# A change to a kernel

A Trainium2 kernel in raw Bass. Each change is traced through the code before it is run; then its result is given, and at the end why.

## The inputs

From the reference program:

~~~python
kernel_name = 'mk_seq_preln_d1_jaxref_r8_b5dda9'
_drawn_inputs = setup_inputs
def setup_inputs(seed: int=0):
    np.random.seed(seed)
    _w = jnp.asarray
    def _L0_attn_setup():
        import jax, jax.numpy as jnp
        import numpy as np
        B, S, D = (2, 256, 256)
        H = 16
        HD = D // H
        key = jax.random.key(seed)
        k1, k2, k3, k4, k5 = jax.random.split(key, 5)
        x = jax.random.normal(k1, (B, S, D), dtype=jnp.bfloat16)
        W_qkv = (jax.random.normal(k2, (D, 3 * D), dtype=jnp.float32) * (1.0 / np.sqrt(D))).astype(jnp.bfloat16)
        b_qkv = (jax.random.normal(k3, (3 * D,), dtype=jnp.float32) * 0.02).astype(jnp.bfloat16)
        W_out = (jax.random.normal(k4, (D, D), dtype=jnp.float32) * (1.0 / np.sqrt(D))).astype(jnp.bfloat16)
        b_out = (jax.random.normal(k5, (D,), dtype=jnp.float32) * 0.02).astype(jnp.bfloat16)
        return {'x': x, 'W_qkv': W_qkv, 'b_qkv': b_qkv, 'W_out': W_out, 'b_out': b_out}
    _L0_attn_in = _L0_attn_setup()
    def _L0_ffn_setup():
        import jax, jax.numpy as jnp
        import numpy as np
        DIM = 256
        HID = 704
        ZERO_POINT = 128.0
        def _qlinear(x, wq, scale):
            W = (wq.astype(jnp.float32) - ZERO_POINT) * scale[:, None]
            return jnp.einsum('bsd,hd->bsh', x, W)
        key = jax.random.key(seed)
        ks = jax.random.split(key, 7)
        B, S = (4, 256)
        sg = jax.random.uniform(ks[1], (HID,)) * (0.02 / np.sqrt(DIM)) + 0.0001
        su = jax.random.uniform(ks[3], (HID,)) * (0.02 / np.sqrt(DIM)) + 0.0001
        sd = jax.random.uniform(ks[5], (DIM,)) * (0.02 / np.sqrt(HID)) + 0.0001
        return {'x': jax.random.normal(ks[0], (B, S, DIM), dtype=jnp.float32), 'wq_gate': jax.random.randint(ks[2], (HID, DIM), 0, 32, dtype=jnp.int32), 's_gate': sg, 'wq_up': jax.random.randint(ks[4], (HID, DIM), 0, 32, dtype=jnp.int32), 's_up': su, 'wq_down': jax.random.randint(ks[6], (DIM, HID), 0, 32, dtype=jnp.int32), 's_down': sd}
    _L0_ffn_in = _L0_ffn_setup()
    _d = {'L0_attn_x': _L0_attn_in['x'], 'L0_attn_W_qkv': _L0_attn_in['W_qkv'], 'L0_attn_b_qkv': _L0_attn_in['b_qkv'], 'L0_attn_W_out': _L0_attn_in['W_out'], 'L0_attn_b_out': _L0_attn_in['b_out'], 'L0_ffn_wq_gate': _L0_ffn_in['wq_gate'], 'L0_ffn_s_gate': _L0_ffn_in['s_gate'], 'L0_ffn_wq_up': _L0_ffn_in['wq_up'], 'L0_ffn_s_up': _L0_ffn_in['s_up'], 'L0_ffn_wq_down': _L0_ffn_in['wq_down'], 'L0_ffn_s_down': _L0_ffn_in['s_down']}
    _x0 = _d['L0_attn_x']
    _d['L0_attn_x'] = jax.random.normal(jax.random.fold_in(jax.random.key(seed), 1), (4, 512, 256), dtype=_x0.dtype)
    del _x0
    return _d
def setup_inputs(seed=0):
    import zlib
    import numpy as np
    out = dict(_drawn_inputs(seed))
    spreads = {}
    factors = {'L0_attn_b_out': 2.936, 'L0_ffn_s_gate': 8.0, 'L0_ffn_s_up': 8.0, 'L0_ffn_s_down': 8.0}
    for name, (base, spread) in spreads.items():
        noise = np.random.default_rng([zlib.crc32(name.encode()), seed]).standard_normal(out[name].shape)
        drawn = base * np.exp(spread * noise) if base else spread * noise
        out[name] = jnp.asarray(drawn.astype(out[name].dtype))
    for name, factor in factors.items():
        out[name] = (out[name] * factor).astype(out[name].dtype)
    return out
~~~

## The kernel

This version passes the check below.

~~~python
import concourse.bass as bass
from concourse import mybir
from contextlib import ExitStack
def preln_attention_ffn(nc, x, w_qkv, b_qk, b_v, w_out, b_out, wq_gate, wq_up, wq_down, s_gate, s_gate_rest,
                        s_up, s_up_rest, s_down, out):
    f32, bf16, i32 = mybir.dt.float32, mybir.dt.bfloat16, mybir.dt.int32
    ALU, ACT, AX = mybir.AluOpType, mybir.ActivationFunctionType, mybir.AxisListType
    B, S, D = x.shape
    H = 16
    HD = D // H
    HID = wq_gate.shape[1]
    P = 128
    KT = D // P
    QT = S // P
    GH = 4
    G = H // GH
    U = G * QT
    HT = (HID + P - 1) // P
    HP = [min(P, HID - P * i) for i in range(HT)]
    ZERO_POINT = 128.0
    EPS = 1e-5
    SCALE = float(HD) ** -0.5
    MASKED = -1.0e30
    FOLD = 16
    PARTS = 3
    HALVES = [[(0, 4, 4)], [(0, 4, 2)], [(0, 2, 1), (2, 2, 1)], [(0, 2, 1), (2, 2, 1)]]
    FIRST_HALF = [0, 1, 2, 4]
    NGH = 6
    NH = G * NGH
    RING = 2
    AHEAD = 2 * QT
    COLS = [GH * P * (qt + 1) for qt in range(QT)]
    COL0 = [sum(COLS[:qt]) for qt in range(QT)]
    XQ = 4
    QK = (("K0", 1, 0, 2, D), ("Q0", 0, 0, 0, 0), ("K1", 1, 1, 3, D + P), ("Q1", 0, 1, 1, P))
    PJ = 1 + len(QK) + 2
    MIX_USES = ["OT", "W0", "W1", "FT"]
    KEY_LOADS = 16 * GH
    FFN_LOADS = 16 * 9
    ATTN_LOADS = 16 * 4
    LAG_MAX = 1
    LAG_EXP = 2
    LAG_SUM = 4
    LAG_SCALE = 5
    LAG_TRANSPOSE = 5
    LAG_PV = 7
    LAG = 8
    START = 12
    AT = {"OT": 11, "W0": 12, "W1": 12, "norm2": 13, "FT": 13, "silu0": 4, "silu1": 10, "y0": 12, "y1": 15,
          "whole": 0, "hi": 1, "mid": 4, "lo": 8, "down": 9}
    OWN_GATE_AT = {14: (0,), 15: (1,)}
    OWN_GATES = sum(len(steps) for steps in OWN_GATE_AT.values())
    GATE_AT = {0: (2,), 1: (3,), 2: (4,), 3: (5,), 4: (6,), 5: (7,), 6: (8,), 7: (9,), 8: (10,), 9: (11,)}
    DOWN_AT = {6: (0,), 7: (1,), 8: (2,), 9: (3,), 10: (4,), 11: (5,), 12: (6,), 13: (7,), 14: (8, 9), 15: (10, 11)}
    KEYS_AT = {0: (0,), 1: (1,), 3: (2,), 5: (3,)}
    SUBTRACT_BY_POOL = ((3,), (3,), (3,), (3,))
    DIVIDE_BY_POOL = ((), (), (), ())
    HALF = S // 2
    HQ = QT // 2
    TAIL_BANKS = 4
    def use(b, name):
        return len(MIX_USES) * b + MIX_USES.index(name)
    with ExitStack() as ctx:
        def sb(name, shape, dt):
            return ctx.enter_context(nc.sbuf_tensor(name, shape, dt))
        def pb(name, shape, dt):
            return ctx.enter_context(nc.psum_tensor(name, shape, dt))
        def sem(name):
            return ctx.enter_context(nc.semaphore(name))
        x_sb = sb("x_sb", [P, B * QT, D], bf16)
        xn = sb("xn", [P, B * QT, D], bf16)
        wqkv = sb("wqkv", [P, KT, 3 * D], bf16)
        wout = sb("wout", [P, KT, D], bf16)
        bias_qk = sb("bias_qk", [P, 4], bf16)
        bias_v = sb("bias_v", [P, D], bf16)
        bias_out = sb("bias_out", [P, D], bf16)
        sdown = sb("sdown", [P, D], f32)
        sgate = sb("sgate", [P, HT], f32)
        sup = sb("sup", [P, HT], f32)
        ident = sb("ident", [P, P], bf16)
        mask = sb("mask", [P, GH, P], bf16)
        half = sb("half", [P, QT], f32)
        stats = sb("stats", [P, QT, 6], f32)
        meanvar = sb("meanvar", [P, QT, 2], f32)
        mean_r = sb("mean_r", [P, QT], bf16)
        var_r = sb("var_r", [P, QT], bf16)
        veps = sb("veps", [P, QT], bf16)
        dev = sb("dev", [P, QT], bf16)
        rdev = sb("rdev", [P, QT], f32)
        centred = sb("centred", [P, QT, D], bf16)
        xnT = sb("xnT", [P, KT, S], bf16)
        x1T = sb("x1T", [P, KT, S], bf16)
        q_dense = sb("q_dense", [P, 2, B * S], bf16)
        k_dense = sb("k_dense", [P, 2, B * S], bf16)
        k_alone = sb("k_alone", [P, H, S], bf16)
        v_all = sb("v_all", [P, B * QT, D], bf16)
        probs = sb("probs", [P, 2, sum(COLS)], bf16)
        probsT = sb("probsT", [P, sum(COLS) // P, P], bf16)
        top = sb("top", [P, AHEAD, GH], bf16)
        total = sb("total", [P, AHEAD, GH], bf16)
        rtotal = sb("rtotal", [P, AHEAD, GH], f32)
        o_all = sb("o_all", [P, B * QT, D], bf16)
        oT = sb("oT", [P, KT, S], bf16)
        p_sb = sb("p_sb", [P, QT, D], bf16)
        wg_i = sb("wg_i", [P, KT, HID], i32)
        wu_i = sb("wu_i", [P, KT, HID], i32)
        wd_i = sb("wd_i", [P, HT, D], i32)
        wg = sb("wg", [P, PARTS, KT, HID], bf16)
        wu = sb("wu", [P, PARTS, KT, HID], bf16)
        wg_f = wg_i[:, :, :].bitcast(f32)
        wu_f = wu_i[:, :, :].bitcast(f32)
        wd = wd_i[:, :, :].bitcast(f32)
        gate = sb("gate", [P, 2, HT, HALF], f32)
        up = sb("up", [P, 2, HT, HALF], f32)
        y_out = sb("y_out", [P, B * QT, D], f32)
        ps_s = pb("ps_s", [P, RING, 2, S], f32)
        ps_o = pb("ps_o", [P, S], f32)
        ps_x = pb("ps_x", [P, S], f32)
        ps_g = pb("ps_g", [P, 2, HALF], f32)
        ps_y = pb("ps_y", [P, HQ, D], f32)
        ps_t = ps_x[:, :].bitcast(bf16)
        in_x0 = sem("in_x0")
        in_x = sem("in_x")
        in_w = sem("in_w")
        in_attn = sem("in_attn")
        in_ffn = sem("in_ffn")
        in_keys = [sem(f"in_keys{g}") for g in range(G)]
        blank = sem("blank")
        consts = sem("consts")
        zeroed = sem("zeroed")
        spare = sem("spare")
        ln_stat = sem("ln_stat")
        ln_var = sem("ln_var")
        ln_round = sem("ln_round")
        ln_eps = sem("ln_eps")
        ln_dev = sem("ln_dev")
        ln_recip = sem("ln_recip")
        ln_centred = sem("ln_centred")
        ln_done = sem("ln_done")
        proj_ready = sem("proj_ready")
        proj_read = sem("proj_read")
        x_ready = sem("x_ready")
        x_read = sem("x_read")
        v_ready = sem("v_ready")
        qk_ready = sem("qk_ready")
        scores_ready = sem("scores_ready")
        scores_out = sem("scores_out")
        top_done = sem("top_done")
        diff_ready = sem("diff_ready")
        pool_diff_ready = sem("pool_diff_ready")
        exp_done = sem("exp_done")
        total_done = sem("total_done")
        recip_done = sem("recip_done")
        probs_ready = sem("probs_ready")
        pool_probs_ready = sem("pool_probs_ready")
        in_probsT = [sem(f"in_probsT{i}") for i in range(XQ)]
        unit_done = sem("unit_done")
        o_out = sem("o_out")
        p_biased = sem("p_biased")
        x1_ready = sem("x1_ready")
        w_whole = sem("w_whole")
        w_rest = sem("w_rest")
        wd_whole = sem("wd_whole")
        gu_ready = sem("gu_ready")
        gu_read = sem("gu_read")
        silu_done = sem("silu_done")
        hid_ready = sem("hid_ready")
        y_ready = sem("y_ready")
        y_read = sem("y_read")
        y_done = sem("y_done")
        stored = sem("stored")
        passed = sem("passed")
        def wait(eng, sem, value):
            if not isinstance(value, int) or value > 0:
                eng.wait_ge(sem, value)
        def wait_apart(eng, sem, value):
            if not isinstance(value, int) or value > 0:
                eng.wait_ge(sem, value)
                eng.sem_inc(passed, 1)
        def in_turns(eng, turn, beside, before=lambda *_: None):
            def place(b, t):
                def at(back):
                    i = t - back
                    if isinstance(b, int) and ((b == 0 and i < 0) or (b == B - 1 and i >= U)):
                        return None
                    return b + i // U, i % U
                return at
            for t in range(START):
                turn(place(0, t))
            for w in range(U):
                before(0, w, False)
                turn(place(0, START + w))
                beside(0, w, False)
            with eng.Fori(1, B - 1) as b:
                for w in range(U):
                    before(b, w, True)
                    turn(place(b, START + w))
                    beside(b, w, True)
            for w in range(U):
                before(B - 1, w, True)
                turn(place(B - 1, START + w))
                beside(B - 1, w, True)
        def shared(b, u):
            per_batch = [bool(DIVIDE_BY_POOL[v % QT]) for v in range(U)]
            return sum(per_batch) * b + sum(per_batch[:u + 1])
        def unit_cols(u):
            qt = u % QT
            return probs[:, (u // QT) % 2, COL0[qt]:COL0[qt] + COLS[qt]]
        def unit_heads(u):
            return unit_cols(u).rearrange("p (h k) -> p h k", h=GH)
        def tile_of(buf, b, t):
            return buf[:, bass.ds(QT * b + t, 1), :].rearrange("p a d -> p (a d)")
        proj_banks = [ps_x[:, :]] + [ps_s[:, j // 2, j % 2, :] for j in range(len(QK))] + [
            ps_g[:, :, :].rearrange("p j s -> p (j s)"), ps_y[:, :, :].rearrange("p q d -> p (q d)")]
        def gate_up_bank(n, tail):
            m = (n - OWN_GATES + 1) % TAIL_BANKS if tail else 0
            if m == 0:
                return ps_g[:, :, :]
            return ps_s[:, (m - 1) // 2, (m - 1) % 2, :].rearrange("p (j s) -> p j s", j=2)
        block = ctx.enter_context(nc.Block())
        @block.sync
        def _(sp):
            def load_keys(b, g):
                t, r = divmod(g * GH * HD, P)
                wait_apart(sp, qk_ready, 4 * b + 2 * t + 1)
                for j in range(GH):
                    rows = slice(r + HD * j, r + HD * (j + 1))
                    sp.dma_start(k_alone[rows, GH * g + j, :],
                                 k_dense[rows, t, bass.ds(S * b, S)]).then_inc(in_keys[g], 16)
            def transpose_probs(b, u):
                qt = u % QT
                c = COL0[qt] // P
                wait_apart(sp, unit_done, U * b + u + 1 - XQ + AHEAD)
                wait_apart(sp, probs_ready, U * b + u + 1)
                if DIVIDE_BY_POOL[qt]:
                    wait_apart(sp, pool_probs_ready, shared(b, u))
                sp.dma_start_transpose(out=probsT[:, c:c + COLS[qt] // P, :],
                                       in_=unit_cols(u)).then_inc(in_probsT[u % XQ], 16)
            ov = out.rearrange("b (t p) d -> p b t d", p=P)
            def store(b, i):
                wait_apart(sp, y_done, 2 * b + i + 1)
                sp.dma_start(ov[:, bass.ds(b, 1), HQ * i:HQ * (i + 1), :].rearrange("p a t d -> p (a t) d"),
                             y_out[:, bass.ds(QT * b + HQ * i, HQ), :]).then_inc(stored, 16)
            def attention_turn(at):
                if at(LAG_TRANSPOSE):
                    transpose_probs(*at(LAG_TRANSPOSE))
            def beside(b, w, ffn):
                if not isinstance(b, int) or b < B - 1:
                    for g in KEYS_AT.get(w, ()):
                        wait_apart(sp, scores_ready, NH * b + NGH * (g + 1))
                        load_keys(b + 1, g)
                for i in range(2):
                    if ffn and w == min(AT[f"y{i}"] + 1, U - 1):
                        store(b - 1, i)
            xv = x.rearrange("b (t p) d -> p (b t) d", p=P)
            sp.dma_start(x_sb[:, 0:QT, :], xv[:, 0:QT, :]).then_inc(in_x0, 16)
            sp.dma_start(wqkv[:, :, :], w_qkv.rearrange("(k p) n -> p k n", p=P)).then_inc(in_w, 16)
            sp.dma_start(x_sb[:, QT:B * QT, :], xv[:, QT:B * QT, :]).then_inc(in_x, 16)
            sp.dma_start(wout[:, :, :], w_out.rearrange("(k p) n -> p k n", p=P)).then_inc(in_attn, 16)
            for dst, src in ((wg_i, wq_gate), (wu_i, wq_up)):
                sp.dma_start(dst[:, :, :], src.rearrange("(k p) h -> p k h", p=P)).then_inc(in_ffn, 16)
            sp.dma_start(wd_i[:, 0:HT - 1, :],
                         wq_down[0:P * (HT - 1), :].rearrange("(t p) d -> p t d", p=P)).then_inc(in_ffn, 16)
            sp.dma_start(wd_i[0:HP[-1], HT - 1, :], wq_down[P * (HT - 1):HID, :]).then_inc(in_ffn, 16)
            sp.wait_ge(zeroed, 1)
            for g in range(G):
                load_keys(0, g)
            in_turns(sp, attention_turn, beside)
            store(B - 1, 0)
            store(B - 1, 1)
            sp.wait_ge(stored, 16 * 2 * B)
        @block.gpsimd
        def _(pool):
            def deviation(k):
                pool.wait_ge(ln_eps, k + 1)
                pool.tensor_tensor(dev[:, :], veps[:, :], half[:, :], ALU.pow).then_inc(ln_dev, 1)
            def bias_values(b):
                pool.wait_ge(proj_read, PJ * (b + 2))
                v = v_all[:, bass.ds(QT * b, QT), :]
                pool.tensor_tensor(v, v, bias_v[:, :].unsqueeze(1).to_broadcast([P, QT, D]),
                                   ALU.add).then_inc(v_ready, 1)
            def hidden(b, i):
                pool.wait_ge(silu_done, 2 * b + i + 1)
                pool.tensor_tensor(gate[:, i, :, :], gate[:, i, :, :], up[:, i, :, :], ALU.mult).then_inc(hid_ready, 1)
            def add_residual(b, i):
                y = y_out[:, bass.ds(QT * b + HQ * i, HQ), :]
                pool.wait_ge(y_read, 2 * b + i + 2)
                pool.tensor_tensor(y, y, x_sb[:, bass.ds(QT * b + HQ * i, HQ), :], ALU.add).then_inc(y_done, 1)
            def rests(part):
                for j, (rest, w) in enumerate(((wg_f, wg), (wu_f, wu))):
                    pool.wait_ge(w_whole, 2 * (part + 1) + j + 1)
                    pool.tensor_tensor(rest, rest, w[:, part, :, :], ALU.subtract).then_inc(w_rest, 1)
            def subtract_max(b, u):
                wait_apart(pool, top_done, U * b + u + 1)
                for h in SUBTRACT_BY_POOL[u % QT]:
                    v = unit_heads(u)[:, h, :]
                    done = pool.tensor_scalar(v, v, top[:, u % AHEAD, h:h + 1], None, ALU.subtract)
                done.then_inc(pool_diff_ready, 1)
            def divide_by_sum(b, u):
                wait_apart(pool, recip_done, U * b + u + 1)
                for h in DIVIDE_BY_POOL[u % QT]:
                    v = unit_heads(u)[:, h, :]
                    done = pool.tensor_scalar(v, v, rtotal[:, u % AHEAD, h:h + 1], None, ALU.mult)
                done.then_inc(pool_probs_ready, 1)
            def attention_turn(at):
                if at(LAG_MAX):
                    subtract_max(*at(LAG_MAX))
                if at(LAG_SCALE) and DIVIDE_BY_POOL[at(LAG_SCALE)[1] % QT]:
                    divide_by_sum(*at(LAG_SCALE))
            def before(b, w, ffn):
                if w == AT["norm2"]:
                    deviation(b + B)
            def beside(b, w, ffn):
                for part, name in enumerate(("hi", "mid")):
                    if not ffn and w == AT[name] + 1:
                        rests(part)
                for i in range(2):
                    if ffn and w == AT[f"silu{i}"]:
                        hidden(b - 1, i)
                    if ffn and w == AT[f"y{i}"]:
                        add_residual(b - 1, i)
            pool.memset(half[:, :], 0.5).then_inc(blank, 1)
            pool.memset(ident[:, :], 0.0).then_inc(blank, 1)
            pool.memset(mask[:, :, :], 0.0).then_inc(blank, 1)
            pool.wait_ge(blank, 3)
            pool.affine_select(out=ident[:, :], in_=ident[:, :], compare_op=ALU.not_equal, fill=1.0, base=0,
                               pattern=[[-1, P]], channel_multiplier=1).then_inc(consts, 1)
            pool.affine_select(out=mask[:, :, :], in_=mask[:, :, :], compare_op=ALU.is_ge, fill=MASKED, base=0,
                               pattern=[[0, GH], [-1, P]], channel_multiplier=1).then_inc(consts, 1)
            pool.memset(k_alone[:, :, :].rearrange("p h s -> p (h s)").bitcast(f32), 0.0).then_inc(zeroed, 1)
            deviation(0)
            pool.wait_ge(in_attn, ATTN_LOADS)
            with pool.Fori(0, B - 1) as b:
                deviation(b + 1)
                bias_values(b)
            bias_values(B - 1)
            in_turns(pool, attention_turn, beside, before)
            for i in range(2):
                add_residual(B - 1, i)
        @block.scalar
        def _(act):
            def blocks_out(value, dst):
                act.wait_ge(x_ready, value + 1)
                nc.scalar.copy(dst[:, :, :].rearrange("p k s -> p (k s)"), ps_t).then_inc(x_read, 1)
            def projections_out(b):
                act.wait_ge(proj_ready, PJ * b + 1)
                nc.scalar.copy(xnT[:, :, :].rearrange("p k s -> p (k s)"), ps_t).then_inc(proj_read, 1)
                for j, (_, key, t, _, _) in enumerate(QK, 1):
                    act.wait_ge(proj_ready, PJ * b + j + 1)
                    nc.scalar.copy((q_dense, k_dense)[key][:, t, bass.ds(S * b, S)], proj_banks[j]).then_inc(proj_read, 1)
                for i in range(2):
                    j = 1 + len(QK) + i
                    act.wait_ge(proj_ready, PJ * b + j + 1)
                    nc.scalar.copy(v_all[:, bass.ds(QT * b + 2 * i, 2), :],
                                   proj_banks[j].rearrange("p (t d) -> p t d", t=2)).then_inc(proj_read, 1)
            def projection_out(b, i):
                if i == 0:
                    act.wait_ge(x1_ready, b + 1)
                act.wait_ge(x_ready, use(b, f"W{i}") + 1)
                nc.scalar.copy(p_sb[:, 2 * i:2 * i + 2, :],
                               ps_x[:, :].rearrange("p (t d) -> p t d", t=2)).then_inc(x_read, 1)
            def scores_to_sbuf(b, u):
                qt = u % QT
                w = P * (qt + 1)
                act.wait_ge(unit_done, U * b + u + 1)
                for i, (h0, nh, per_bank) in enumerate(HALVES[qt]):
                    k = FIRST_HALF[qt] + i
                    act.wait_ge(scores_ready, NH * b + NGH * (u // QT) + k + 1)
                    src = ps_s[:, k % RING, 0:nh // per_bank, 0:per_bank * w]
                    dst = unit_cols(u)[:, w * h0:w * (h0 + nh)].rearrange("p (a k) -> p a k", a=nh // per_bank)
                    nc.scalar.copy(dst, src).then_inc(scores_out, 1)
            def exponentials(b, u):
                act.wait_ge(diff_ready, U * b + u + 1)
                act.wait_ge(pool_diff_ready, U * b + u + 1)
                nc.scalar.activation(unit_cols(u), unit_cols(u), ACT.Exp, scale=SCALE).then_inc(exp_done, 1)
            def gate_up_out(b, n, tail):
                i, t = divmod(n, HT)
                h = HP[t]
                bank = gate_up_bank(n, tail)
                if t == 0:
                    act.wait_ge(y_ready, 2 * b + i + 1)
                act.wait_ge(gu_ready, 2 * HT * b + n + 1)
                nc.scalar.activation(gate[0:h, i, t, :], bank[0:h, 0, :], ACT.Copy, scale=sgate[0:h, t:t + 1])
                nc.scalar.activation(up[0:h, i, t, :], bank[0:h, 1, :], ACT.Copy,
                                     scale=sup[0:h, t:t + 1]).then_inc(gu_read, 1)
            def silu(b, i):
                act.wait_ge(gu_read, 2 * HT * b + HT * (i + 1) + 1)
                nc.scalar.activation(gate[:, i, :, :], gate[:, i, :, :], ACT.Silu).then_inc(silu_done, 1)
            def whole_weights(w):
                for j, (src, whole, dst) in enumerate(((wg_i, wg_f, wg), (wu_i, wu_f, wu))):
                    if w == AT["whole"]:
                        nc.scalar.activation(whole, src[:, :, :], ACT.Copy, bias=-ZERO_POINT).then_inc(w_whole, 1)
                    for part, name in enumerate(("hi", "mid", "lo")):
                        if w == AT[name]:
                            if part == 0:
                                act.wait_ge(w_whole, j + 1)
                            else:
                                act.wait_ge(w_rest, 2 * (part - 1) + j + 1)
                            nc.scalar.copy(dst[:, part, :, :], whole).then_inc(w_whole, 1)
                if w == AT["down"]:
                    nc.scalar.activation(wd[:, 0:HT - 1, :], wd_i[:, 0:HT - 1, :], ACT.Copy,
                                         bias=-ZERO_POINT).then_inc(wd_whole, 1)
                    nc.scalar.activation(wd[0:HP[-1], HT - 1, :], wd_i[0:HP[-1], HT - 1, :], ACT.Copy,
                                         bias=-ZERO_POINT).then_inc(wd_whole, 1)
            def attention_turn(at):
                if at(0):
                    scores_to_sbuf(*at(0))
                if at(LAG_EXP):
                    exponentials(*at(LAG_EXP))
            def beside(b, w, ffn):
                if not ffn:
                    whole_weights(w)
                if w == AT["OT"]:
                    blocks_out(use(b, "OT"), oT)
                for i in range(2):
                    if w == AT[f"W{i}"]:
                        projection_out(b, i)
                    if ffn and w == AT[f"silu{i}"]:
                        silu(b - 1, i)
                if w == AT["FT"]:
                    blocks_out(use(b, "FT"), x1T)
            def before(b, w, ffn):
                for n in OWN_GATE_AT.get(w, ()):
                    gate_up_out(b, n, False)
                for n in GATE_AT.get(w, ()) if ffn else ():
                    gate_up_out(b - 1, n, False)
            act.dma_start(bias_qk[:, :], b_qk).then_inc(in_attn, 16)
            act.dma_start(bias_v[:, :], b_v.partition_broadcast(P)).then_inc(in_attn, 16)
            act.dma_start(bias_out[:, :], b_out.partition_broadcast(P)).then_inc(in_attn, 16)
            act.dma_start(sdown[:, :], s_down.partition_broadcast(P)).then_inc(in_ffn, 16)
            for dst, src, rest in ((sgate, s_gate, s_gate_rest), (sup, s_up, s_up_rest)):
                act.dma_start(dst[:, 0:HT - 1], src).then_inc(in_ffn, 16)
                act.dma_start(dst[0:HP[-1], HT - 1:HT], rest).then_inc(in_ffn, 16)
            act.sem_inc(scores_out, RING)
            act.sem_inc(gu_read, 1)
            act.sem_inc(proj_read, PJ)
            act.sem_inc(x_read, 1)
            with act.Fori(0, B) as b:
                projections_out(b)
            act.wait_ge(in_ffn, FFN_LOADS)
            act.wait_ge(spare, 2)
            in_turns(act, attention_turn, beside, before)
            for n in range(OWN_GATES, 2 * HT):
                gate_up_out(B - 1, n, True)
                if n % HT == HT - 1:
                    silu(B - 1, n // HT)
        @block.vector
        def _(dve):
            def layernorm(k, b, fold=1):
                wait_apart(dve, ln_done, QT * k)
                for t in range(QT):
                    nc.vector.bn_stats(stats[:, t, :], tile_of(x_sb, b, t)).then_inc(ln_stat, 1)
                wait_apart(dve, ln_stat, QT * (k + 1))
                for t in range(QT):
                    nc.vector.bn_aggr(meanvar[:, t, :], stats[:, t, :]).then_inc(ln_var, 1)
                dve.wait_ge(ln_var, QT * (k + 1))
                nc.vector.tensor_copy(var_r[:, :], meanvar[:, :, 1]).then_inc(ln_round, 1)
                nc.vector.tensor_copy(mean_r[:, :], meanvar[:, :, 0]).then_inc(ln_round, 1)
                dve.wait_ge(ln_round, 2 * (k + 1))
                nc.vector.tensor_scalar(veps[:, :], var_r[:, :], EPS, None, ALU.add).then_inc(ln_eps, 1)
                for t in range(QT):
                    nc.vector.tensor_scalar(centred[:, t, :], tile_of(x_sb, b, t), mean_r[:, t:t + 1], None,
                                            ALU.subtract).then_inc(ln_centred, 1)
                dve.wait_ge(ln_dev, k + 1)
                nc.vector.reciprocal(rdev[:, :], dev[:, :]).then_inc(ln_recip, 1)
                wait_apart(dve, ln_centred, QT * (k + 1))
                dve.wait_ge(ln_recip, k + 1)
                for t in range(QT):
                    nc.vector.tensor_scalar(tile_of(xn, b, t).rearrange("p (r a) -> p r a", r=fold),
                                            centred[:, t, :].rearrange("p (a r) -> p r a", r=fold),
                                            rdev[:, t:t + 1], None, ALU.mult).then_inc(ln_done, 1)
            def bias_queries_keys(b):
                for j, (_, key, t, col, _) in enumerate(QK, 1):
                    v = (q_dense, k_dense)[key][:, t, bass.ds(S * b, S)]
                    dve.wait_ge(proj_read, PJ * (b + 1) + j + 1)
                    nc.vector.tensor_scalar(v, v, bias_qk[:, col:col + 1], None, ALU.add).then_inc(qk_ready, 1)
            def find_max(b, u):
                k = FIRST_HALF[u % QT] + len(HALVES[u % QT])
                dve.wait_ge(scores_out, RING + NH * b + NGH * (u // QT) + k)
                for h in range(GH):
                    v = unit_heads(u)[:, h, :]
                    done = nc.vector.tensor_scalar(v, v, 1.0, MASKED, ALU.mult, ALU.max,
                                                   accum_out=top[:, u % AHEAD, h:h + 1])
                done.then_inc(top_done, 1)
            def subtract_max(b, u):
                dve.wait_ge(top_done, U * b + u + 1)
                for h in range(GH):
                    if h in SUBTRACT_BY_POOL[u % QT]:
                        continue
                    v = unit_heads(u)[:, h, :]
                    done = nc.vector.tensor_scalar(v, v, top[:, u % AHEAD, h:h + 1], None, ALU.subtract)
                done.then_inc(diff_ready, 1)
            def sum_exponentials(b, u):
                dve.wait_ge(exp_done, U * b + u + 1)
                for h in range(GH):
                    v = unit_heads(u)[:, h, :]
                    done = nc.vector.tensor_scalar(v, v, 1.0, 0.0, ALU.mult, ALU.add,
                                                   accum_out=total[:, u % AHEAD, h:h + 1])
                done.then_inc(total_done, 1)
            def invert_sum(b, u):
                dve.wait_ge(total_done, U * b + u + 1)
                nc.vector.reciprocal(rtotal[:, u % AHEAD, :], total[:, u % AHEAD, :]).then_inc(recip_done, 1)
            def divide_by_sum(b, u):
                dve.wait_ge(recip_done, U * b + u + 1)
                for h in range(GH):
                    if h in DIVIDE_BY_POOL[u % QT]:
                        continue
                    v = unit_heads(u)[:, h, :]
                    done = nc.vector.tensor_scalar(v, v, rtotal[:, u % AHEAD, h:h + 1], None, ALU.mult)
                done.then_inc(probs_ready, 1)
            def heads_out(b, u):
                g = u // QT
                w = GH * HD
                dve.wait_ge(unit_done, U * b + u + 1 + AHEAD)
                nc.vector.tensor_copy(o_all[:, bass.ds(QT * b, QT), w * g:w * (g + 1)],
                                      ps_o[:, 0:QT * w].rearrange("p (t c) -> p t c", t=QT)).then_inc(o_out, 1)
            def attention_turn(at):
                if at(LAG) and at(LAG)[1] % QT == QT - 1:
                    heads_out(*at(LAG))
                if at(LAG_SUM):
                    sum_exponentials(*at(LAG_SUM))
                if at(LAG_MAX):
                    find_max(*at(LAG_MAX))
                if at(LAG_SUM):
                    invert_sum(*at(LAG_SUM))
                if at(LAG_MAX):
                    subtract_max(*at(LAG_MAX))
                if at(LAG_SUM):
                    divide_by_sum(*at(LAG_SUM))
            def residual(b):
                dve.wait_ge(x_read, use(b, "W1") + 2)
                nc.vector.tensor_tensor(p_sb[:, :, :], p_sb[:, :, :],
                                        bias_out[:, :].unsqueeze(1).to_broadcast([P, QT, D]), ALU.add).then_inc(p_biased, 1)
                v = x_sb[:, bass.ds(QT * b, QT), :]
                dve.wait_ge(p_biased, b + 1)
                nc.vector.tensor_tensor(v, v, p_sb[:, :, :], ALU.add).then_inc(x1_ready, 1)
            def second_norm(k, b):
                wait_apart(dve, x1_ready, b + 2)
                layernorm(k, b)
            def finish_half(b, i):
                y = y_out[:, bass.ds(QT * b + HQ * i, HQ), :]
                dve.wait_ge(y_ready, 2 * b + i + 3)
                nc.vector.tensor_tensor(y, ps_y[:, :, :], sdown[:, :].unsqueeze(1).to_broadcast([P, HQ, D]),
                                        ALU.mult).then_inc(y_read, 1)
            def beside(b, w, ffn):
                for i in range(2):
                    if ffn and w == AT[f"y{i}"]:
                        finish_half(b - 1, i)
            def before(b, w, ffn):
                if w == AT["norm2"]:
                    residual(b)
                    second_norm(b + B, b)
            nc.vector.memset(gate[HP[-1]:P, :, HT - 1, :], 0.0).then_inc(spare, 1)
            nc.vector.memset(up[HP[-1]:P, :, HT - 1, :], 0.0).then_inc(spare, 1)
            dve.sem_inc(o_out, 1)
            dve.sem_inc(x1_ready, 1)
            dve.sem_inc(y_read, 1)
            dve.wait_ge(in_x0, 16)
            layernorm(0, 0, FOLD)
            dve.wait_ge(in_attn, ATTN_LOADS)
            dve.wait_ge(in_x, 16)
            with dve.Fori(0, B - 1) as b:
                layernorm(b + 1, b + 1, FOLD)
                bias_queries_keys(b)
            bias_queries_keys(B - 1)
            dve.wait_ge(in_ffn, FFN_LOADS)
            in_turns(dve, attention_turn, beside, before)
            for i in range(2):
                dve.wait_ge(silu_done, 2 * B - 1 + i)
                nc.vector.tensor_tensor(gate[:, i, :, :], gate[:, i, :, :], up[:, i, :, :], ALU.mult).then_inc(hid_ready, 1)
            finish_half(B - 1, 0)
            finish_half(B - 1, 1)
        @block.tensor
        def _(pe):
            def transpose_blocks(src, b):
                for k in range(KT):
                    for t in range(QT):
                        done = nc.tensor.transpose(ps_t[:, S * k + P * t:S * k + P * (t + 1)],
                                                   tile_of(src, b, t)[:, P * k:P * k + P], ident[:, :])
                return done
            def rows_times(bank, lhsT, rhs, i):
                for a in range(2):
                    t = 2 * i + a
                    for k in range(KT):
                        done = nc.tensor.matmul(bank[:, D * a:D * a + D], lhsT[:, k, P * t:P * t + P], rhs(k),
                                                start=(k == 0), stop=(k == KT - 1))
                return done
            def project(b):
                pe.wait_ge(ln_done, QT * (b + 1))
                pe.wait_ge(proj_read, PJ * b + 1)
                transpose_blocks(xn, b).then_inc(proj_ready, 1)
                pe.wait_ge(proj_read, PJ * (b + 1) + 1)
                for j, (*_, col) in enumerate(QK, 1):
                    for k in range(KT):
                        done = nc.tensor.matmul(proj_banks[j], wqkv[:, k, col:col + P], xnT[:, k, :],
                                                start=(k == 0), stop=(k == KT - 1))
                    done.then_inc(proj_ready, 1)
                for i in range(2):
                    rows_times(proj_banks[1 + len(QK) + i], xnT, lambda k: wqkv[:, k, 2 * D:3 * D],
                               i).then_inc(proj_ready, 1)
            def scores(b, u):
                g, qt = divmod(u, QT)
                w = P * (qt + 1)
                if qt == 0 and g % 2 == 0:
                    pe.wait_ge(qk_ready, 4 * b + g + 2)
                if qt == 0:
                    pe.wait_ge(in_keys[g], KEY_LOADS * (b + 1))
                for i, (h0, nh, per_bank) in enumerate(HALVES[qt]):
                    k = FIRST_HALF[qt] + i
                    pe.wait_ge(scores_out, NH * b + NGH * g + k + 1)
                    if qt == 0:
                        nc.tensor.matmul(ps_s[:, k % RING, 0, :], ident[:, :],
                                         mask[:, :, :].rearrange("p h k -> p (h k)"), start=True, stop=False)
                    for j in range(nh):
                        a, c = divmod(j, per_bank)
                        bank = ps_s[:, k % RING, a, :]
                        h = GH * g + h0 + j
                        done = nc.tensor.matmul(bank[:, w * c:w * (c + 1)],
                                                q_dense[:, h // 8, bass.ds(S * b + P * qt, P)], k_alone[:, h, 0:w],
                                                start=(qt > 0), stop=(qt == 0 and j == nh - 1))
                        if qt > 0:
                            done = nc.tensor.matmul(bank[:, w * (c + 1) - P:w * (c + 1)], ident[:, :], mask[:, 0, :],
                                                    start=False, stop=True)
                    done.then_inc(scores_ready, 1)
            def head_products(b, u):
                g, qt = divmod(u, QT)
                if u == 0:
                    pe.wait_ge(v_ready, b + 1)
                pe.wait_ge(in_probsT[u % XQ], 16 * (U // XQ * b + u // XQ + 1))
                if qt == 0:
                    pe.wait_ge(o_out, G * b + g + 1)
                for h in range(GH):
                    c = GH * HD * qt + HD * h
                    for kb in range(qt + 1):
                        block = COL0[qt] // P + (qt + 1) * h + kb
                        v = tile_of(v_all, b, kb)
                        f = HD * (GH * g + h)
                        done = nc.tensor.matmul(ps_o[:, c:c + HD], probsT[:, block, :], v[:, f:f + HD],
                                                start=(kb == 0), stop=(kb == qt))
                done.then_inc(unit_done, 1)
            def gate_up(b, n, tail):
                i, t = divmod(n, HT)
                h = HP[t]
                bank = gate_up_bank(n, tail)
                if n == 0:
                    pe.wait_ge(w_whole, 8)
                    pe.wait_ge(x_read, use(b, "FT") + 2)
                pe.wait_ge(gu_read, 2 * HT * b + n + 1 - (TAIL_BANKS - 1 if tail else 0))
                for j, w in enumerate((wg, wu)):
                    for m in range(PARTS * KT):
                        done = nc.tensor.matmul(bank[0:h, j, :], w[:, m // KT, m % KT, P * t:P * t + h],
                                                x1T[:, m % KT, HALF * i:HALF * (i + 1)], start=(m == 0),
                                                stop=(m == PARTS * KT - 1))
                done.then_inc(gu_ready, 1)
            def down(b, i, tiles):
                pe.wait_ge(hid_ready, 2 * b + i + 1)
                pe.wait_ge(wd_whole, 2)
                pe.wait_ge(y_read, 2 * b + i + 1)
                for t in tiles:
                    h = HP[t]
                    for q in range(HQ):
                        done = nc.tensor.matmul(ps_y[:, q, :], gate[0:h, i, t, P * q:P * q + P], wd[0:h, t, :],
                                                start=(t == 0 and q == 0), stop=(t == HT - 1), skip_group_check=True)
                if HT - 1 in tiles:
                    done.then_inc(y_ready, 1)
            def project_out(b, name):
                if name == "OT":
                    pe.wait_ge(o_out, G * (b + 1) + 1)
                    pe.wait_ge(x_read, use(b, name) + 1)
                    transpose_blocks(o_all, b).then_inc(x_ready, 1)
                else:
                    pe.wait_ge(x_read, use(b, name) + 1)
                    rows_times(ps_x[:, :], oT, lambda k: wout[:, k, :], int(name[1])).then_inc(x_ready, 1)
            def ffn_input(b):
                pe.wait_ge(ln_done, QT * (B + b + 1))
                pe.wait_ge(x_read, use(b, "FT") + 1)
                transpose_blocks(xn, b).then_inc(x_ready, 1)
            def attention_turn(at):
                if at(0):
                    scores(*at(0))
                if at(LAG_PV):
                    head_products(*at(LAG_PV))
            def beside(b, w, ffn):
                for name in ("OT", "W0", "W1"):
                    if w == AT[name]:
                        project_out(b, name)
                if w == AT["FT"]:
                    ffn_input(b)
                if ffn:
                    for n in DOWN_AT.get(w, ()):
                        down(b - 1, n // HT, (n % HT,))
            def before(b, w, ffn):
                for n in OWN_GATE_AT.get(w, ()):
                    gate_up(b, n, False)
                for n in GATE_AT.get(w, ()) if ffn else ():
                    gate_up(b - 1, n, False)
            pe.sem_inc(unit_done, AHEAD)
            pe.sem_inc(y_ready, 2)
            pe.wait_ge(consts, 2)
            pe.wait_ge(in_w, 16)
            with pe.Fori(0, B) as b:
                project(b)
            pe.wait_ge(proj_read, PJ * (B + 1))
            pe.wait_ge(in_attn, ATTN_LOADS)
            in_turns(pe, attention_turn, beside, before)
            pe.wait_ge(scores_out, NH * B + RING)
            for n in range(OWN_GATES, 2 * HT):
                gate_up(B - 1, n, True)
            down(B - 1, 0, range(HT))
            down(B - 1, 1, range(HT))
_INS = ["x", "w_qkv", "b_qk", "b_v", "w_out", "b_out", "wq_gate", "wq_up", "wq_down", "s_gate", "s_gate_rest",
        "s_up", "s_up_rest", "s_down"]
def kernel(**inputs):
    import numpy as _np
    import concourse.bacc as _bacc
    from concourse import mybir as _mybir
    from concourse.bass_utils import run_bass_kernel_spmd as _run
    P, FOLD = 128, 16
    given = {name: _np.asarray(a) for name, a in inputs.items()}
    D = given["L0_attn_x"].shape[-1]
    HID = given["L0_ffn_s_gate"].shape[0]
    full = HID // P * P
    b_qkv = given["L0_attn_b_qkv"]
    laid = {
        "x": given["L0_attn_x"],
        "w_qkv": given["L0_attn_W_qkv"].reshape(D // FOLD, FOLD, -1).transpose(1, 0, 2).reshape(D, -1),
        "b_qk": b_qkv[:2 * D].reshape(-1, P).T,
        "b_v": b_qkv[2 * D:],
        "w_out": given["L0_attn_W_out"],
        "b_out": given["L0_attn_b_out"],
        "wq_gate": given["L0_ffn_wq_gate"].T,
        "wq_up": given["L0_ffn_wq_up"].T,
        "wq_down": given["L0_ffn_wq_down"].T,
        "s_gate": given["L0_ffn_s_gate"][:full].reshape(-1, P).T,
        "s_gate_rest": given["L0_ffn_s_gate"][full:].reshape(-1, 1),
        "s_up": given["L0_ffn_s_up"][:full].reshape(-1, P).T,
        "s_up_rest": given["L0_ffn_s_up"][full:].reshape(-1, 1),
        "s_down": given["L0_ffn_s_down"],
    }
    nc = _bacc.Bacc("TRN2", target_bir_lowering=False, num_devices=1)
    arrays, args = {}, []
    for name in _INS:
        a = _np.ascontiguousarray(laid[name])
        arrays[f"in_{name}"] = a
        args.append(nc.dram_tensor(f"in_{name}", a.shape, _mybir.dt.from_np(a.dtype), kind="ExternalInput").ap())
    args.append(nc.dram_tensor("out", given["L0_attn_x"].shape, _mybir.dt.float32, kind="ExternalOutput").ap())
    preln_attention_ffn(nc, *args)
    r = _run(nc, [arrays], core_ids=[0])
    return r.results[0]["out"]
~~~

## The check

Each version is built for the chip and then run in the instruction-level simulator with its race detector on. The run must end, and the outputs must be finite and agree with the reference within bounds. A version can fail by a data race, a semaphore race, a deadlock, NaN or inf, wrong values, a read of memory that it has not written, or a refusal by the build. The simulator fills memory that was never written with NaN and refuses most reads of bytes that still belong to an earlier tile.

## Change 1, to the kernel above

~~~diff
--- before.py
+++ after.py
@@ -34,6 +34,7 @@
     XQ = 4
     QK = (("K0", 1, 0, 2, D), ("Q0", 0, 0, 0, 0), ("K1", 1, 1, 3, D + P), ("Q1", 0, 1, 1, P))
     PJ = 1 + len(QK) + 2
+    WARMING_PRODUCTS, IDLE_PRODUCTS, NORM_PRODUCTS = 10, 3, 0
     MIX_USES = ["OT", "W0", "W1", "FT"]
     KEY_LOADS = 16 * GH
     FFN_LOADS = 16 * 9
@@ -335,8 +336,6 @@
                 bias_values(b)
             bias_values(B - 1)
             in_turns(pool, attention_turn, beside, before)
-            for i in range(2):
-                add_residual(B - 1, i)
         @block.scalar
         def _(act):
             def blocks_out(value, dst):
@@ -568,8 +567,12 @@
             for i in range(2):
                 dve.wait_ge(silu_done, 2 * B - 1 + i)
                 nc.vector.tensor_tensor(gate[:, i, :, :], gate[:, i, :, :], up[:, i, :, :], ALU.mult).then_inc(hid_ready, 1)
-            finish_half(B - 1, 0)
-            finish_half(B - 1, 1)
+            for i in range(2):
+                finish_half(B - 1, i)
+                y = y_out[:, QT * (B - 1) + HQ * i:QT * (B - 1) + HQ * (i + 1), :]
+                dve.wait_ge(y_read, 2 * B + i)
+                nc.vector.tensor_tensor(y, y, x_sb[:, QT * (B - 1) + HQ * i:QT * (B - 1) + HQ * (i + 1), :],
+                                        ALU.add).then_inc(y_done, 1)
         @block.tensor
         def _(pe):
             def transpose_blocks(src, b):
@@ -585,10 +588,15 @@
                         done = nc.tensor.matmul(bank[:, D * a:D * a + D], lhsT[:, k, P * t:P * t + P], rhs(k),
                                                 start=(k == 0), stop=(k == KT - 1))
                 return done
+            def keep_warm(bank, products):
+                for _ in range(products):
+                    nc.tensor.matmul(bank, ident[:, :], mask[:, :, :].rearrange("p h k -> p (h k)"),
+                                     start=True, stop=True)
             def project(b):
                 pe.wait_ge(ln_done, QT * (b + 1))
                 pe.wait_ge(proj_read, PJ * b + 1)
                 transpose_blocks(xn, b).then_inc(proj_ready, 1)
+                keep_warm(ps_o[:, :], IDLE_PRODUCTS)
                 pe.wait_ge(proj_read, PJ * (b + 1) + 1)
                 for j, (*_, col) in enumerate(QK, 1):
                     for k in range(KT):
@@ -672,8 +680,9 @@
                     pe.wait_ge(x_read, use(b, name) + 1)
                     rows_times(ps_x[:, :], oT, lambda k: wout[:, k, :], int(name[1])).then_inc(x_ready, 1)
             def ffn_input(b):
+                pe.wait_ge(x_read, use(b, "FT") + 1)
+                keep_warm(ps_x[:, :], NORM_PRODUCTS)
                 pe.wait_ge(ln_done, QT * (B + b + 1))
-                pe.wait_ge(x_read, use(b, "FT") + 1)
                 transpose_blocks(xn, b).then_inc(x_ready, 1)
             def attention_turn(at):
                 if at(0):
@@ -697,6 +706,7 @@
             pe.sem_inc(unit_done, AHEAD)
             pe.sem_inc(y_ready, 2)
             pe.wait_ge(consts, 2)
+            keep_warm(ps_o[:, :], WARMING_PRODUCTS)
             pe.wait_ge(in_w, 16)
             with pe.Fori(0, B) as b:
                 project(b)
~~~

### Trace

1. The diff, hunk by hunk.
 - Constants: `WARMING_PRODUCTS, IDLE_PRODUCTS, NORM_PRODUCTS = 10, 3, 0`.
 - Pool: the tail `add_residual(B - 1, i)` goes. It held two waits on `y_read`, two adds into `y_out` and two increments of `y_done`.
 - DVE tail: after each `finish_half(B - 1, i)`, a wait on `y_read`, an add over `y_out` and `x_sb`, and an increment of `y_done`.
 - PE: `keep_warm` is defined. It multiplies `ident` by `mask` into a bank.
 - `project`: three products into `ps_o` between the transposes and the `proj_read` wait.
 - `ffn_input`: the `x_read` wait moves ahead of the `ln_done` wait, with zero products between.
 - PE start: ten products into `ps_o` after `consts`, before `in_w`.

2. Sizes. x is (4, 512, 256), so B=4, S=512, D=256, QT=4, HQ=2, G=4, U=16. PSUM: `ps_s` takes 4 banks, and `ps_o`, `ps_x`, `ps_g` and `ps_y` take one each, which makes 8. No storage is added.

3. Legality of `keep_warm`. The stationary operand is `ident`, bf16 [128,128]. The moving operand is `mask` flattened, 4*128 = 512 bf16 columns. The output is fp32 [128,512], 2 KiB, exactly one bank. This is the shape `scores` already uses for `ps_s[:, k % RING, 0, :]`. The values are 0 or about -1e30, finite in fp32.

4. Are `ident` and `mask` written before the ten products? `pe.wait_ge(consts, 2)` stands before the call. Both `affine_select`s increment `consts`, 2 in all, and they waited for `blank` 3. Neither tensor is written later.

5. Does anything else use `ps_o` during projection? `proj_banks` lists `ps_x`, four `ps_s` banks, `ps_g` and `ps_y`, not `ps_o`. Its only reader is `heads_out` on DVE, after `unit_done`, which a later PE matmul increments. The Trainium skill's TensorE page states that matmuls start and complete in program order, so the junk writes land before those of `head_products`.

6. Do the leftover bits in `ps_o` spoil the head products? Each output slice begins with `start=(kb == 0)`, which overwrites. For qt=0..3 and four heads, 16 slices of 16 columns fill columns 0..255, the very range `heads_out` reads (`QT * w` = 256). Columns 256..511 keep junk and are not read.

7. `ffn_input` order. For b=0, FT is use 3, so `x_read` must be 4, that is the initial 1 plus OT, W0 and W1. `ln_done` for `layernorm(B + b)` follows `residual(b)`, which itself waits for `use(b, "W1") + 2` = 4. Both conditions are still needed before the transposes and neither needs this PE instruction. No cycle arises, and zero products are issued between them.

8. The DVE tail's `y_read` values. Initial 1; batches 0..2 add 6, giving 7; `finish_half(3, 0)` gives 8 and `finish_half(3, 1)` gives 9. The new waits are 2*4+0 = 8 and 2*4+1 = 9. These match, and they cover the same-engine read after write of `y_out`. PE's `down(3, 1)` needs `y_read` 8, which is supplied before DVE waits for `y_ready` 10, so no deadlock arises.

9. Operands of the DVE add. `y_out` fp32 and `x_sb` bf16 are both in SBUF, all partitions, start partition 0. The tiles are QT*3+2i, two at a time: 12–13 and 14–15, [128,2,256] on both sides. `x_sb` of batch 3 was last written by DVE's `residual(3)`, and `second_norm` waited for `x1_ready`. Legal and ordered.

10. Who increments `y_done` now? Pool gives six: `add_residual(b - 1, i)` for b=1..3. DVE gives two. SP waits for 1..6 in the batches, then 7 and 8. Before the change a single queue gave all eight, so a count named one particular add.

11. Is Pool's sixth increment ordered before DVE's first? Pool's sixth is `add_residual(2, 1)` at b=3, w=15. What Pool signals to others near the end: `hidden(2, 1)` at w=10, `add_residual(2, 0)` at w=12, `deviation(7)` before w=13, then `add_residual(2, 1)`. `subtract_max` ended at w=4. Nothing follows on Pool, since the tail was removed.

12. DVE's path to its first increment: `ln_dev` 8 from `deviation(7)`, `finish_half(2, 1)` at w=15, `silu_done` 7 and 8, `finish_half(3, 0)` with `y_ready` 9, `y_read` 8, then the add. ACT's `silu` waits on `gu_read`. PE's `down(3, 0)` waits on `hid_ready` 7, `y_read` 7 and `wd_whole`. None waits on `y_done` or on any Pool work later than `deviation(7)`. Only SP waits on `y_done`, and the `stored` that its stores raise is read by SP itself. The sixth and seventh increments are unordered.

13. Contrast: `hid_ready` is also shared by Pool (6) and DVE (2). There Pool's last, at w=10, precedes `deviation(7)`, and DVE waits for `ln_dev` 8 before its own tail increments. That pair is ordered; `y_done` has no such edge.

14. Consequence. `store(2, 1)` at b=3, w=15 does `wait_apart(sp, y_done, 6)`. Five from Pool plus one from DVE also makes 6, while Pool may still be adding into tiles 10–11 that this DMA reads. Likewise 7 can be 6+1 or 5+2. In likely timing Pool's short add finishes long before the tail's ten gate/up tiles, so the values would come out right; the orders remain possible.

15. Weighing. The warming products, the moved wait and the counts of `y_read` close. What remains is `y_done` with two unordered incrementers and a wait for 6 that either can meet. That is a semaphore race, met before any observable wrong store. The doubt lies in whether the detector reports it when the actual schedule keeps the increments far apart. The forecast is a report of a semaphore race on `y_done`.

Verdict before the run: it fails with a semaphore race (chance of passing: 27 in 100).

### Result

The version failed with a semaphore race.

~~~text
SemaphoreRace: DVE (I-3168) increments semaphore 154:y_done from 6 to 7 and is not ordered after SP (I-604)'s wait for it >= 6, which can be met by Pool (I-908) (incremented it to 6) and also by this update: on hardware the wait may pass after either.
~~~

## Trying a fix

Step 14 found it: I-3168 is the tail add on DVE, I-604 the wait of `store(2, 1)` for 6, I-908 Pool's sixth increment. DVE's increments must follow Pool's six; a DVE wait for `y_done` 6 before the tail supplies that without another semaphore.

~~~diff
--- before.py
+++ after.py
@@ -568,4 +568,5 @@
                 dve.wait_ge(silu_done, 2 * B - 1 + i)
                 nc.vector.tensor_tensor(gate[:, i, :, :], gate[:, i, :, :], up[:, i, :, :], ALU.mult).then_inc(hid_ready, 1)
+            dve.wait_ge(y_done, 2 * (B - 1))
             for i in range(2):
                 finish_half(B - 1, i)
~~~

Only Pool can bring `y_done` to 6, so both DVE increments now follow every increment that the waits for 1 to 6 count. Pool's sixth add needs `y_read` 7, which `finish_half(2, 1)` gives before the new wait, so no cycle arises. Increments 7 and 8 come from one queue, as before the change. The remaining risk is a second report hidden by the first; the warming products and the other tail waits show none. Chance of passing: 91 in 100.

The patched version passed the check.

The run confirms that the detector accepts both engines on `y_done` once DVE has waited for 6; the patched version was not run on a chip. The patch cures the fault. It orders slightly more than the fault requires: the wait also holds `finish_half(3, 0)`, and through `y_read` 8 PE's `down(3, 1)`, behind Pool's last add. Only the two tail adds needed it, so it could stand after `finish_half`.

## Why change 1 failed

An increment that could also meet a wait must be ordered after that wait, or after the increments that the wait counted. The check's message names the first of these orders; the patch supplies the second, and the check accepts it. The tail adds were ordered after neither. In the earlier kernel the same SP waits were safe, because all eight increments came from Pool's one sequence.

A chip can be harmed: the Trainium skill's overview says engines run in parallel and synchronize only through semaphores. A delayed Pool add could still be changing tiles 10–11 while the DMA reads them. That order is likely rare and was not run.

The trace in hindsight. The forecast of a failure by a semaphore race on `y_done` was right. Steps 10 to 12 and 14 decided it, and they hold. The result settles the doubt of step 15: the detector does report the pair when the increments probably lie far apart in time. The patched version still has the warming products, the moved `x_read` wait and the DVE tail adds, which supports steps 4 to 9 for the simulator. The contrast in step 13 is supported too, since `hid_ready` is still shared in the patched version.

To carry over. When the last steps of a job move to another engine but keep incrementing the same semaphore, look for an edge to the new engine's first increment from the old engine's last one, or from the waits that the old engine's increments are meant to meet. Matching totals do not show one.
